# A change to a kernel

A Trainium2 kernel in raw Bass. Each change is traced through the code before it is run; then its result is given, and at the end why.

## The inputs

The reference program's inputs, by name, type and shape:

~~~text
x: float32 [2, 1024, 256]
itok_B_0_63: int32 [2]
itok_B_0_2: int32 [2]
L0_cond_W: float32 [64, 256, 256]
L0_cond_b: float32 [64, 256]
L1_cond_wi: float32 [5, 256, 1024]
L1_cond_wo: float32 [5, 1024, 256]
L1_cond_swi: float32 [2, 256, 1024]
L1_cond_swo: float32 [2, 1024, 256]
L1_cond_g1: float32 [768, 256]
L1_cond_g2: float32 [256, 3]
~~~

## The kernel

This version passes the check below. Parts that the changes do not touch are left out, as marked.

~~~python
from contextlib import ExitStack
import concourse.bass as bass
from concourse import mybir
P = 128
F32 = mybir.dt.float32
F32R = mybir.dt.float32r
I32 = mybir.dt.int32
ALU = mybir.AluOpType
ACT = mybir.ActivationFunctionType
AX = mybir.AxisListType
TOK = 512
DC = 2
# ... lines 13 to 21 stand in the diff
SPLIT = S4 + P
PLAIN = A22 + P
PAIRS = [((0, 0), (0, 1)), ((1, 1), (1, 0)), ((0, 0), (1, 0)), ((1, 1), (0, 1))]
# ... lines 25 to 30 stand in the diff
def build(nc, x_t, cat_w, cat_b, mlp_w, mlp_ids, cat_ids, g1, g2, out_t):
    B, _, _, S = x_t.shape
    D = DC * P
    HALVES = S // TOK
    CATS = cat_w.shape[0]
    BANKS = mlp_w.shape[0]
    EXPERTS = BANKS - SHARED
    assert B == 2 and HALVES == 2
    with ExitStack() as ctx:
        def sb(name, shape, dt=F32, within=ctx):
            return within.enter_context(nc.sbuf_tensor(name, shape, dt))
        def psum(name):
            return ctx.enter_context(nc.psum_tensor(name, [P, TOK], F32))
        def sem(name):
            return ctx.enter_context(nc.semaphore(name))
        x1 = sb("x1", [P, B, HALVES, DC, TOK])
        part_hi = sb("part_hi", [P, len(PARTS), TOK], F32R)
        part_lo = sb("part_lo", [P, len(PARTS), TOK], F32R)
        t_raw = sb("t_raw", [P, 4, TOK])
        t_hi = sb("t_hi", [P, 2, 4, TOK], F32R)
        t_lo = sb("t_lo", [P, 2, 4, TOK], F32R)
        staged = sb("staged", [P, 2, RAW])
        m_hi = sb("m_hi", [P, SLOTS, SPLIT], F32R)
        m_lo = sb("m_lo", [P, SLOTS, SPLIT], F32R)
        kept = sb("kept", [P, 3, TOK])
        g1_sb = sb("g1_sb", [P, 3 * DC, D])
        g2_sb = sb("g2_sb", [P, DC, 3])
        bias = sb("bias", [P, B, DC])
        ones = sb("ones", [P, P])
        gate_part = sb("gate_part", [P, B, D])
        gate_h = sb("gate_h", [P, B * DC])
        logit_half = sb("logit_half", [P, B, 3])
        logit_part = sb("logit_part", [P, B, 3])
        neg_max = sb("neg_max", [P, B])
        exps = sb("exps", [P, B, 3])
# ... lines 66 to 71 stand in the diff
            w_raw = sb("w_raw", [P, B, DC * D], F32, early)
            w_hi = sb("w_hi", [P, B, DC * D], F32R, early)
            w_lo = sb("w_lo", [P, B, DC * D], F32R, early)
        y = sb("y", [P, KEPT, 2, DC * TOK])
        h_hi = sb("h_hi", [P, 2, 4, TOK], F32R)
        h_lo = sb("h_lo", [P, 2, 4, TOK], F32R)
        acc = [[psum(f"acc{s}{d}") for d in range(DC)] for s in range(2)]
        chain = psum("chain")
        left = psum("left")
        right = psum("right")
# ... lines 82 to 90 stand in the diff
        x_first_hi = sem("x_first_hi")
        x_split = [[sem(f"x_split{b}{t}") for t in range(HALVES)] for b in range(B)]
        w_hi_ready = sem("w_hi_ready")
        w_split = [sem(f"w_split{b}") for b in range(B)]
        layer0_done = sem("layer0_done")
        x1_ready = sem("x1_ready")
        part_hi_ready = sem("part_hi_ready")
        part_split = sem("part_split")
        b12_hi_ready = sem("b12_hi_ready")
        b12_split = sem("b12_split")
        t_ready = sem("t_ready")
        t_hi_ready = sem("t_hi_ready")
        t_split = sem("t_split")
        sums_ready = sem("sums_ready")
        m_hi_ready = sem("m_hi_ready")
        m_split = sem("m_split")
        direct_done = sem("direct_done")
        chain_done = sem("chain_done")
        left_done = sem("left_done")
        right_done = sem("right_done")
        kept_ready = sem("kept_ready")
        hidden_ready = sem("hidden_ready")
        h_hi_ready = sem("h_hi_ready")
        h_split = sem("h_split")
        outputs_done = sem("outputs_done")
        y_first = sem("y_first")
        y_second = sem("y_second")
# ... lines 118 to 125 left out
        added = [[sem(f"added{b}{t}") for t in range(HALVES)] for b in range(B)]
        last_added = sem("last_added")
        out_written = sem("out_written")
        def x1_part(b, t, d):
            return x1[:, b, t, d, :]
        def x1_tile(b, t):
            return x1[:, b, t, :, :].rearrange("p d n -> p (d n)")
        def x_part(tensor, b, t, d):
            return tensor[:, b, t, d, :]
        def y_part(q, side, d):
# ... lines 136 to 149 stand in the diff
            return 8 * j + DC * (i + 1)
        def acc_done(q, side, d):
            return 8 * (q * GROUPS + GROUPS - 1) + 4 * side + DC + d + 1
        block = ctx.enter_context(nc.Block())
        @block.sync
# ... lines 155 to 165 stand in the diff
                    bank = bass.ds(mlp, 1)
# ... lines 167 to 176 stand in the diff
            for b in range(B):
                sp.wait_ge(added[b][0], 3)
                sp.dma_start(out_t[b, :, :, 0:TOK], x1[:, b, 0, :, :]).then_inc(out_written, 16)
            for n, (b, t) in enumerate(PAIRS[PASSES[-1][1]]):
                for d in range(DC):
                    sp.wait_ge(last_added, n * DC + d + 1)
                    sp.dma_start(out_t[b, :, d, t * TOK:(t + 1) * TOK], x1_part(b, t, d)).then_inc(out_written, 16)
            sp.wait_ge(out_written, 16 * (B + 2 * DC))
        @block.gpsimd
# ... lines 186 to 211 stand in the diff
                if pair:
                    pool.wait_ge(t_split, 4 * pair)
                subtract(t1, x1_part(c, u, 0), x1_part(b, t, 0)).then_inc(t_ready, 1)
                pool.wait_ge(t_ready, 4 * pair + 1)
                subtract(t2, x1_part(c, u, 1), t1).then_inc(t_ready, 1)
                subtract(t3, x1_part(c, u, 1), x1_part(c, u, 0)).then_inc(t_ready, 1)
                pool.wait_ge(t_ready, 4 * pair + 2)
                subtract(t4, x1_part(b, t, 1), t2).then_inc(t_ready, 1)
            def split_sums(pair):
# ... lines 221 to 237 stand in the diff
                    pool.wait_ge(x1_ready, 8)
                    pair_sums(pair)
                if j in (4, 7, 11):
# ... lines 241 to 257 stand in the diff
                nc.scalar.copy(part_hi[:, n, :], x1_part(b, t, d)).then_inc(part_hi_ready, 1)
            def keep(j, n):
                act.wait_ge(chain_done, before(j, 4) + n + 1)
                if j > DIRECT:
                    act.wait_ge(hidden_ready, before(j, 3))
                nc.scalar.copy(kept[:, n, :], chain[:]).then_inc(kept_ready, 1)
            def hidden_hi(j, i):
# ... lines 265 to 271 stand in the diff
                    act.wait_ge(hidden_ready, before(j, 3) + {0: 1, 2: 2, 3: 3}[i])
                nc.scalar.activation(h_hi[:, j % 2, i, :], hidden[i][:], ACT.Relu).then_inc(h_hi_ready, 1)
            def t_hi_of(pair, i):
                if pair >= 2:
# ... lines 276 to 328 stand in the diff
                for pair, first in ((1, 2), (2, 5), (3, 9)):
                    if j in (first, first + 1):
                        for n in range((j - first) * 2, (j - first) * 2 + 2):
                            t_hi_of(pair, n)
                if j == 4 * GROUPS + 3:
                    act.wait_ge(logits_done, 1)
                    act.wait_ge(neg_max_ready, 1)
                    for b in range(B):
                        nc.scalar.activation(exps[:, b, :], left[:, 8 + b * 3:11 + b * 3], ACT.Exp, bias=neg_max[:, b:b + 1],
                                             accum_out=exp_sum[:, b:b + 1]).then_inc(exps_ready, 1)
        @block.vector
        def _(dve):
            def subtract(out, a, b):
                return nc.vector.tensor_tensor(out, a, b, ALU.subtract)
            def make_x1(b, t, d):
                dve.wait_ge(layer0_done, b * 4 + t * DC + d + 1)
                nc.vector.scalar_tensor_tensor(out=x1_part(b, t, d), in0=acc[t][d][:], scalar=bias[:, b, d:d + 1],
                                               in1=x1_part(b, t, d), op0=ALU.add, op1=ALU.add).then_inc(x1_ready, 1)
            def part_lo_of(n):
# ... lines 348 to 354 stand in the diff
            def add_kept(out, product, n):
                nc.vector.tensor_tensor(out[:], product[:], kept[:, n, :], ALU.add).then_inc(hidden_ready, 1)
            def gate_partial(q):
                kind, pair = PASSES[q]
                for side, (b, t) in enumerate(PAIRS[pair]):
                    if t:
                        continue
                    for d in range(DC):
                        row = g1_sb[:, kind * DC + d, :]
                        first_token = y[:, q, side, d * TOK:d * TOK + 1]
                        if side == 0:
                            dve.wait_ge(y_first, q * DC + d + 1)
                        else:
                            dve.wait_ge(y_second, q * DC + d + 1)
# ... lines 369 to 371 left out
                        else:
                            dve.wait_ge(gate_sums, gate_count[0])
                            nc.vector.scalar_tensor_tensor(out=gate_part[:, b, :], in0=row, scalar=first_token,
                                                           in1=gate_part[:, b, :], op0=ALU.mult, op1=ALU.add
# ... lines 376 to 378 left out
            def gate_logits():
                dve.wait_ge(gate_hidden_done, 1)
                nc.vector.tensor_scalar(gate_h[:], left[:, 0:B * DC], 0.0, None, ALU.max).then_inc(gate_steps, 1)
# ... lines 382 to 385 left out
                for b in range(B):
                    dve.wait_ge(gate_steps, b + 2)
                    nc.vector.scalar_tensor_tensor(out=logit_part[:, b, :], in0=g2_sb[:, 1, :],
                                                   scalar=gate_h[:, b * DC + 1:b * DC + 2], in1=logit_half[:, b, :],
                                                   op0=ALU.mult, op1=ALU.add).then_inc(gate_steps, 1)
            def gate_max():
                dve.wait_ge(logits_done, 1)
                nc.vector.tensor_reduce(neg_max[:], left[:, 8:8 + B * 3].rearrange("p (b k) -> p b k", b=B), AX.X, ALU.max,
# ... lines 394 to 401 left out
            def add_tile(q, side):
                kind, pair = PASSES[q]
                b, t = PAIRS[pair][side]
                if kind and t == 0:
                    dve.wait_ge(added[b][t], kind)
                nc.vector.scalar_tensor_tensor(out=x1_tile(b, t), in0=y[:, q, side, :], scalar=mix[:, b, kind:kind + 1],
                                               in1=x1_tile(b, t), op0=ALU.mult, op1=ALU.add).then_inc(added[b][t], 1)
            def add_acc(q, side, d):
                kind, pair = PASSES[q]
                b, t = PAIRS[pair][side]
                dve.wait_ge(outputs_done, acc_done(q, side, d))
                if kind == 1:
                    dve.wait_ge(added[b][t], 1)
                else:
                    dve.wait_ge(added[b][t], 2 + d)
# ... lines 417 to 434 stand in the diff
            part_lo_of(1)
            make_x1(0, 1, 0)
            make_x1(0, 1, 1)
# ... lines 438 to 479 stand in the diff
                if j % GROUPS == 1 and 0 <= q < KEPT:
                    gate_partial(q)
                if j == KEPT * GROUPS + 2:
                    gate_logits()
                if j == KEPT * GROUPS + 3:
                    gate_max()
                    gate_softmax()
                    add_tile(0, 1)
                    add_tile(1, 0)
                if j == KEPT * GROUPS + 5:
                    add_tile(0, 0)
                    add_tile(1, 1)
                if j == KEPT * GROUPS + 6:
                    add_tile(2, 0)
                    add_tile(2, 1)
                if j == KEPT * GROUPS + 7:
                    add_tile(3, 0)
                    add_tile(3, 1)
            for side in range(2):
                for d in range(DC):
                    add_acc(len(PASSES) - 1, side, d)
        @block.tensor
        def _(pe):
            def three(out, w, at, slot, hi, lo, start, stop):
                for n, (half, moving) in enumerate(((m_hi, hi), (m_hi, lo), (m_lo, hi))):
                    last = nc.tensor.matmul(out[:], half[:, slot, at:at + P], moving, start=(start and n == 0),
# ... lines 506 to 543 stand in the diff
                else:
                    moving = (t_sum(1, 0), part(2))
                three(hidden[i], m_hi, blocks[0], slot, *moving[0], True, False)
                three(hidden[i], m_hi, blocks[1], slot, *moving[1], False, True).then_inc(direct_done, 1)
            def product(j, n):
                q = j // GROUPS
                pair = PASSES[q][1]
                alpha, beta = PAIRS[pair]
# ... lines 552 to 559 stand in the diff
                if n == 2:
                    if j == KEPT * GROUPS + 3:
                        pe.wait_ge(gate_steps, 1)
                    if j == KEPT * GROUPS + 4:
                        pe.wait_ge(neg_max_ready, 1)
                        pe.wait_ge(exps_ready, B)
                    three(left, m_hi, A12, slot, *part(part_no(alpha, 1)), True, True).then_inc(left_done, 1)
# ... lines 567 to 577 stand in the diff
                        pe.wait_ge(t_split, 4 * pair + 3)
                    pe.wait_ge(kept_ready, before(j, 3) + 2)
                    three(chain, m_hi, S3, slot, *t_sum(pair, 2), False, True).then_inc(chain_done, 1)
                if n == 4:
                    if new_pair:
                        pe.wait_ge(t_split, 4 * pair + 4)
                    pe.wait_ge(kept_ready, before(j, 3) + 3)
                    three(chain, m_hi, A22, slot, *t_sum(pair, 3), False, True).then_inc(chain_done, 1)
                if n == 3:
# ... lines 587 to 600 stand in the diff
                    elif q <= KEPT:
                        pe.wait_ge((y_first, y_second)[side], (q - 1) * DC + d + 1)
                    else:
                        b, t = PAIRS[PASSES[q][1]][side]
                        pe.wait_ge(added[b][t], 2 + d)
                last = three(acc[side][d], m_hi, WO + f * D + d * P, j % SLOTS,
                             h_hi[:, j % 2, i, :], h_lo[:, j % 2, i, :], first, final)
                last.then_inc(outputs_done, 1)
# ... lines 609 to 633 stand in the diff
                product(j, 6)
                product(j, 5)
                output(j - 1, 1)
                product(j, 7)
                output(j - 1, 2)
                output(j - 1, 3)
                if j == KEPT * GROUPS + 2:
                    pe.wait_ge(h_split, 4 * j + NTH[0])
                    pe.wait_ge(gate_sums, 12)
                    for b in range(B):
                        for d in range(DC):
                            last = nc.tensor.matmul(left[:, b * DC + d:b * DC + d + 1], gate_part[:, b, d * P:(d + 1) * P],
                                                    ones[:, 0:1], start=True, stop=True)
                    last.then_inc(gate_hidden_done, 1)
                if j == KEPT * GROUPS + 3:
                    pe.wait_ge(h_split, 4 * j + NTH[0])
                    pe.wait_ge(gate_steps, 1 + 2 * B)
                    nc.tensor.matmul(left[:, 8:8 + B * 3], ones[:], logit_part[:].rearrange("p b k -> p (b k)"),
# ... lines 652 to 654 left out
                for u in range(4, 8):
                    output(j - 1, u)
            for u in range(8):
                output(N - 1, u)
def kernel(x, itok_B_0_63, itok_B_0_2, L0_cond_W, L0_cond_b, L1_cond_wi, L1_cond_wo, L1_cond_swi, L1_cond_swo,
           L1_cond_g1, L1_cond_g2):
    import numpy as np
    import concourse.bacc as bacc
    from concourse.bass_utils import run_bass_kernel_spmd
    B, S, D = x.shape
    E, _, F = L1_cond_wi.shape
    K = F // (2 * P)
    def feature_major(a, axis):
        a = np.asarray(a)
        return np.swapaxes(a.reshape(*a.shape[:axis], -1, P, *a.shape[axis + 1:]), axis, axis + 1)
    wi = np.concatenate([np.asarray(L1_cond_wi), np.asarray(L1_cond_swi)])
    wo = np.concatenate([np.asarray(L1_cond_wo), np.asarray(L1_cond_swo)])
# ... lines 672 to 678 stand in the diff
        "cat_b": feature_major(L0_cond_b, 1),
        "mlp_w": mlp_w,
        "mlp_ids": np.asarray(itok_B_0_2)[None],
        "cat_ids": np.asarray(itok_B_0_63)[None],
        "g1": feature_major(L1_cond_g1, 0),
        "g2": feature_major(L1_cond_g2, 0),
    }
    arrays = {name: np.ascontiguousarray(a) for name, a in arrays.items()}
    nc = bacc.Bacc("TRN2", target_bir_lowering=False, num_devices=1)
# ... lines 688 to 693 left out
    return np.ascontiguousarray(got.transpose(0, 3, 2, 1)).reshape(B, S, D)
~~~

## The check

Each version is built for the chip and then run in the instruction-level simulator with its race detector on. The run must end, and the outputs must be finite and agree with the reference within bounds. A version can fail by a data race, a semaphore race, a deadlock, NaN or inf, wrong values, a read of memory that it has not written, or a refusal by the build. The simulator fills memory that was never written with NaN and refuses most reads of bytes that still belong to an earlier tile.

## Change 1, to the kernel above

~~~diff
--- before.py
+++ after.py
@@ -13,9 +13,9 @@
 SHARED = 2
 GROUPS = 4
 DIRECT = 2
-WARMUP = 18
+WARMUP = 16
 SLOTS = 3
-RAW_A21, RAW_WO, RAW_A11, RAW_A12, RAW_A22, RAW_S = 0, 128, 640, 768, 896, 1024
+RAW_A21, RAW_S = 896, 1024
 RAW = RAW_S + 4 * P
 WO, A11, A12, A22, S1, S2, S3, S4 = 0, 512, 640, 768, 896, 1024, 1152, 1280
 A21 = S1
@@ -25,6 +25,7 @@
 PASSES = [(0, 0), (0, 1), (1, 2), (2, 2), (1, 3), (2, 3)]
 KEPT = 4
 N = len(PASSES) * GROUPS
+PAD = 40
 PARTS = [(0, 0, 0), (0, 0, 1), (0, 1, 1), (1, 1, 0), (1, 1, 1), (1, 0, 1)]
 ORDER = [0, 2, 1, 3]
 NTH = [1, 3, 2, 4]
@@ -66,6 +67,8 @@
         exp_sum = sb("exp_sum", [P, B])
         inv_sum = sb("inv_sum", [P, B])
         mix = sb("mix", [P, B, 3])
+        table = sb("table", [P, 1])
+        sb("fill", [P, PAD])
         with ExitStack() as early:
             x_hi = sb("x_hi", [P, B, HALVES, DC, TOK], F32R, early)
             x_lo = sb("x_lo", [P, B, HALVES, DC, TOK], F32R, early)
@@ -82,9 +85,10 @@
         corner = psum("corner")
         hidden = [left, chain, corner, right]
         x_loaded = [[[sem(f"x_loaded{b}{t}{d}") for d in range(DC)] for t in range(HALVES)] for b in range(B)]
-        w_loaded = [sem(f"w_loaded{b}") for b in range(B)]
-        bias_loaded = sem("bias_loaded")
+        w_loaded = [[sem(f"w_loaded{b}{d}") for d in range(DC)] for b in range(B)]
+        bias_loaded = [sem(f"bias_loaded{b}") for b in range(B)]
         staged_loaded = [sem(f"staged_loaded{i}") for i in range(2)]
+        wo_loaded = [sem(f"wo_loaded{i}") for i in range(DIRECT)]
         g_loaded = sem("g_loaded")
         ones_ready = sem("ones_ready")
         x_hi_ready = [sem(f"x_hi_ready{b}") for b in range(B)]
@@ -136,14 +140,23 @@
             return y[:, q, side, d * TOK:(d + 1) * TOK]
         def part_no(tile, d):
             return PARTS.index((*tile, d))
-        def load_x(eng, b):
-            for t in range(HALVES):
-                for d in range(DC):
-                    eng.dma_start(x1_part(b, t, d), x_t[b][:, d, t * TOK:(t + 1) * TOK]).then_inc(x_loaded[b][t][d], 16)
+        def load_x(eng, b, t):
+            for d in range(DC):
+                eng.dma_start(x1_part(b, t, d), x_t[b][:, d, t * TOK:(t + 1) * TOK]).then_inc(x_loaded[b][t][d], 16)
+        def group_weights(bank, j, columns):
+            return mlp_w[bank, j % GROUPS:j % GROUPS + 1, :, columns].rearrange("a k p n -> p (a k n)")
         def load_group(eng, bank, j):
-            eng.dma_start(staged[:, j % 2, 0:RAW_S],
-                          mlp_w[bank, j % GROUPS:j % GROUPS + 1].rearrange("a k p n -> p (a k n)")
-                          ).then_inc(staged_loaded[j % 2], 16)
+            if j < DIRECT:
+                eng.dma_start(staged[:, j % 2, A11:RAW_S], group_weights(bank, j, slice(A11, RAW_S))).then_inc(staged_loaded[j % 2], 16)
+                eng.dma_start(staged[:, j % 2, WO:A11], group_weights(bank, j, slice(WO, A11))).then_inc(wo_loaded[j], 16)
+            else:
+                eng.dma_start(staged[:, j % 2, 0:RAW_S], group_weights(bank, j, slice(0, RAW_S))).then_inc(staged_loaded[j % 2], 16)
+        def nth(j, i):
+            return i + 1 if j < DIRECT else NTH[i]
+        def first_part(j):
+            return j + 1 if j < DIRECT else 2 * j + 1
+        def second_part(j):
+            return DIRECT + j + 1 if j < DIRECT else 2 * j + 2
         def before(j, each):
             return (j - DIRECT) * each
         def tile_used(j, i):
@@ -155,11 +168,11 @@
         def _(sp):
             def load_layer0(b):
                 cat = sp.value_load(cat_ids[0:1, b:b + 1], min_val=0, max_val=CATS - 1)
-                sp.dma_start(w_raw[:, b, :], cat_w[bass.ds(cat, 1)].rearrange("a p d n -> p (a d n)")).then_inc(w_loaded[b], 16)
-                sp.dma_start(bias[:, b, :], cat_b[bass.ds(cat, 1)].rearrange("a p d -> p (a d)")).then_inc(bias_loaded, 16)
+                for d in range(DC):
+                    sp.dma_start(w_raw[:, b, d * D:(d + 1) * D], cat_w[bass.ds(cat, 1), :, d].rearrange("a p n -> p (a n)")
+                                 ).then_inc(w_loaded[b][d], 16)
+                sp.dma_start(bias[:, b, :], cat_b[bass.ds(cat, 1)].rearrange("a p d -> p (a d)")).then_inc(bias_loaded[b], 16)
             load_layer0(0)
-            load_x(sp, 1)
-            load_layer0(1)
             for q, (kind, _) in enumerate(PASSES):
                 if kind == 0:
                     mlp = sp.value_load(mlp_ids[0:1, q:q + 1], min_val=0, max_val=EXPERTS - 1)
@@ -167,10 +180,13 @@
                 else:
                     bank = slice(EXPERTS + kind - 1, EXPERTS + kind)
                 for j in range(q * GROUPS, (q + 1) * GROUPS):
-                    if j < 2:
-                        continue
-                    sp.wait_ge(m_split, 2 * (j - 1))
+                    if j >= 2:
+                        sp.wait_ge(m_split, second_part(j - 2))
                     load_group(sp, bank, j)
+                    if j == 1:
+                        for t in range(HALVES):
+                            load_x(sp, 1, t)
+                        load_layer0(1)
                 if q == 0:
                     sp.dma_start(g1_sb[:], g1).then_inc(g_loaded, 16)
                     sp.dma_start(g2_sb[:], g2).then_inc(g_loaded, 16)
@@ -186,26 +202,26 @@
         def _(pool):
             def subtract(out, a, b):
                 return nc.gpsimd.tensor_tensor(out, a, b, ALU.subtract)
+            def split_first(j, second):
+                at, to = (WO, A11) if second else (A11, RAW_S)
+                pool.wait_ge(m_hi_ready, second_part(j) if second else first_part(j))
+                subtract(m_lo[:, j % SLOTS, at:to], staged[:, j % 2, at:to], m_hi[:, j % SLOTS, at:to].bitcast(F32)).then_inc(m_split, 1)
             def split_group(j):
                 raw = staged[:, j % 2, :]
                 pool.wait_ge(staged_loaded[j % 2], 16 * (j // 2 + 1))
-                a21, a11, a12, a22 = (raw[:, at:at + P] for at in (RAW_A21, RAW_A11, RAW_A12, RAW_A22))
+                a11, a12, a22, a21 = (raw[:, at:at + P] for at in (A11, A12, A22, RAW_A21))
                 s1, s2, s3, s4 = (raw[:, RAW_S + i * P:RAW_S + (i + 1) * P] for i in range(4))
-                if j >= DIRECT:
-                    n = before(j, 4)
-                    nc.gpsimd.tensor_tensor(s1, a21, a22, ALU.add).then_inc(sums_ready, 1)
-                    subtract(s3, a11, a21).then_inc(sums_ready, 1)
-                    pool.wait_ge(sums_ready, n + 1)
-                    subtract(s2, s1, a11).then_inc(sums_ready, 1)
-                    pool.wait_ge(sums_ready, n + 3)
-                    subtract(s4, a12, s2).then_inc(sums_ready, 1)
-                pool.wait_ge(m_hi_ready, 2 * j + 1)
-                subtract(m_lo[:, j % SLOTS, 0:PLAIN], raw[:, RAW_WO:RAW_S], m_hi[:, j % SLOTS, 0:PLAIN].bitcast(F32)).then_inc(m_split, 1)
-                pool.wait_ge(m_hi_ready, 2 * j + 2)
-                if j >= DIRECT:
-                    subtract(m_lo[:, j % SLOTS, S1:SPLIT], raw[:, RAW_S:RAW], m_hi[:, j % SLOTS, S1:SPLIT].bitcast(F32)).then_inc(m_split, 1)
-                else:
-                    subtract(m_lo[:, j % SLOTS, A21:A21 + P], a21, m_hi[:, j % SLOTS, A21:A21 + P].bitcast(F32)).then_inc(m_split, 1)
+                n = before(j, 4)
+                nc.gpsimd.tensor_tensor(s1, a21, a22, ALU.add).then_inc(sums_ready, 1)
+                subtract(s3, a11, a21).then_inc(sums_ready, 1)
+                pool.wait_ge(sums_ready, n + 1)
+                subtract(s2, s1, a11).then_inc(sums_ready, 1)
+                pool.wait_ge(sums_ready, n + 3)
+                subtract(s4, a12, s2).then_inc(sums_ready, 1)
+                pool.wait_ge(m_hi_ready, first_part(j))
+                subtract(m_lo[:, j % SLOTS, 0:PLAIN], raw[:, 0:PLAIN], m_hi[:, j % SLOTS, 0:PLAIN].bitcast(F32)).then_inc(m_split, 1)
+                pool.wait_ge(m_hi_ready, second_part(j))
+                subtract(m_lo[:, j % SLOTS, S1:SPLIT], raw[:, RAW_S:RAW], m_hi[:, j % SLOTS, S1:SPLIT].bitcast(F32)).then_inc(m_split, 1)
             def pair_sums(pair):
                 (b, t), (c, u) = PAIRS[pair]
                 t1, t2, t3, t4 = (t_raw[:, i, :] for i in range(4))
@@ -221,17 +237,16 @@
                 for i in range(4):
                     pool.wait_ge(t_hi_ready, 4 * pair + i + 1)
                     subtract(t_lo[:, pair % 2, i, :], t_raw[:, i, :], t_hi[:, pair % 2, i, :].bitcast(F32)).then_inc(t_split, 1)
-            for t in range(HALVES):
-                for d in range(DC):
-                    pool.wait_ge(x_hi_ready[1], t * DC + d + 1)
-                    subtract(x_part(x_lo, 1, t, d), x1_part(1, t, d), x_part(x_hi, 1, t, d).bitcast(F32)).then_inc(x_split[1][t], 1)
-            pool.wait_ge(w_hi_ready, 2)
-            subtract(w_lo[:, 1, :], w_raw[:, 1, :], w_hi[:, 1, :].bitcast(F32)).then_inc(w_split[1], 1)
-            split_group(0)
-            split_group(1)
+            split_first(0, False)
+            split_first(1, False)
+            for d in range(DC):
+                pool.wait_ge(x_hi_ready[1], d + 1)
+                subtract(x_part(x_lo, 1, 0, d), x1_part(1, 0, d), x_part(x_hi, 1, 0, d).bitcast(F32)).then_inc(x_split[1][0], 1)
+            split_first(0, True)
+            split_first(1, True)
             pool.wait_ge(x1_ready, 4)
             pair_sums(0)
-            for j in range(2, N):
+            for j in range(DIRECT, N):
                 split_group(j)
                 if j in (3, 5, 9):
                     pair = (3, 5, 9).index(j) + 1
@@ -241,17 +256,27 @@
                     split_sums((4, 7, 11).index(j) + 1)
         @block.scalar
         def _(act):
+            def split_first_hi(j, second):
+                at, to = (WO, A11) if second else (A11, RAW_S)
+                if second:
+                    act.wait_ge(wo_loaded[j], 16)
+                else:
+                    act.wait_ge(staged_loaded[j % 2], 16)
+                nc.scalar.copy(m_hi[:, j % SLOTS, at:to], staged[:, j % 2, at:to]).then_inc(m_hi_ready, 1)
             def split_hi(j):
                 if j >= SLOTS:
                     act.wait_ge(outputs_done, tile_used(j - SLOTS, 3))
                 act.wait_ge(staged_loaded[j % 2], 16 * (j // 2 + 1))
-                nc.scalar.copy(m_hi[:, j % SLOTS, 0:PLAIN], staged[:, j % 2, RAW_WO:RAW_S]).then_inc(m_hi_ready, 1)
+                nc.scalar.copy(m_hi[:, j % SLOTS, 0:PLAIN], staged[:, j % 2, 0:PLAIN]).then_inc(m_hi_ready, 1)
             def split_hi_sums(j):
-                if j >= DIRECT:
-                    act.wait_ge(sums_ready, before(j + 1, 4))
-                    nc.scalar.copy(m_hi[:, j % SLOTS, S1:SPLIT], staged[:, j % 2, RAW_S:RAW]).then_inc(m_hi_ready, 1)
-                else:
-                    nc.scalar.copy(m_hi[:, j % SLOTS, A21:A21 + P], staged[:, j % 2, RAW_A21:RAW_A21 + P]).then_inc(m_hi_ready, 1)
+                act.wait_ge(sums_ready, before(j + 1, 4))
+                nc.scalar.copy(m_hi[:, j % SLOTS, S1:SPLIT], staged[:, j % 2, RAW_S:RAW]).then_inc(m_hi_ready, 1)
+            def x_hi_of(b, t, d):
+                act.wait_ge(x_loaded[b][t][d], 16)
+                nc.scalar.copy(x_part(x_hi, b, t, d), x1_part(b, t, d)).then_inc(x_hi_ready[b], 1)
+            def w_hi_of(b, d):
+                act.wait_ge(w_loaded[b][d], 16)
+                nc.scalar.copy(w_hi[:, b, d * D:(d + 1) * D], w_raw[:, b, d * D:(d + 1) * D]).then_inc(w_hi_ready, 1)
             def part_hi_of(n):
                 b, t, d = PARTS[n]
                 act.wait_ge(x1_ready, b * 4 + t * DC + d + 1)
@@ -265,7 +290,7 @@
                 if j >= 2:
                     act.wait_ge(outputs_done, tile_used(j - 2, i))
                 if j < DIRECT:
-                    act.wait_ge(direct_done, 4 * j + NTH[i])
+                    act.wait_ge(direct_done, 4 * j + i + 1)
                 elif i == 1:
                     act.wait_ge(chain_done, before(j, 4) + 4)
                 else:
@@ -276,53 +301,56 @@
                     act.wait_ge(right_done, before((pair - 1) * GROUPS, 2))
                 act.wait_ge(t_ready, 4 * pair + i + 1)
                 nc.scalar.copy(t_hi[:, pair % 2, i, :], t_raw[:, i, :]).then_inc(t_hi_ready, 1)
-            load_x(act, 0)
-            mlp = act.value_load(mlp_ids[0:1, 0:1], min_val=0, max_val=EXPERTS - 1)
-            for j in range(2):
-                load_group(act, bass.ds(mlp, 1), j)
-            for d in range(DC):
-                act.wait_ge(x_loaded[0][1][d], 16)
-                nc.scalar.copy(x_part(x_hi, 0, 1, d), x1_part(0, 1, d)).then_inc(x_hi_ready[0], 1)
-            act.wait_ge(w_loaded[0], 16)
-            nc.scalar.copy(w_hi[:, 0, :], w_raw[:, 0, :]).then_inc(w_hi_ready, 1)
-            for t in range(HALVES):
-                for d in range(DC):
-                    act.wait_ge(x_loaded[1][t][d], 16)
-                    nc.scalar.copy(x_part(x_hi, 1, t, d), x1_part(1, t, d)).then_inc(x_hi_ready[1], 1)
-                part_hi_of(t)
-            act.wait_ge(w_loaded[1], 16)
-            nc.scalar.copy(w_hi[:, 1, :], w_raw[:, 1, :]).then_inc(w_hi_ready, 1)
-            split_hi(0)
-            split_hi_sums(0)
+            load_x(act, 0, 0)
+            act.wait_ge(ones_ready, 1)
+            nc.scalar.activation(table[:], ones[:, 0:1], ACT.Relu)
+            load_x(act, 0, 1)
+            for d in range(DC):
+                w_hi_of(0, d)
+            for d in range(DC):
+                x_hi_of(0, 1, d)
+            split_first_hi(0, False)
+            part_hi_of(0)
+            part_hi_of(1)
             act.wait_ge(x1_ready, 3)
             nc.scalar.copy(t_hi[:, 1, 0, :], x1_part(0, 1, 0)).then_inc(b12_hi_ready, 1)
             part_hi_of(2)
-            for j in range(N):
-                if j < DIRECT:
-                    for i in ORDER:
-                        hidden_hi(j, i)
+            split_first_hi(1, False)
+            hidden_hi(0, 0)
+            x_hi_of(1, 0, 0)
+            hidden_hi(0, 1)
+            x_hi_of(1, 0, 1)
+            hidden_hi(0, 2)
+            split_first_hi(0, True)
+            hidden_hi(0, 3)
+            for d in range(DC):
+                w_hi_of(1, d)
+            split_first_hi(1, True)
+            for d in range(DC):
+                x_hi_of(1, 1, d)
+            for i in range(4):
+                hidden_hi(1, i)
+            for n in range(4):
+                t_hi_of(0, n)
+            split_hi(DIRECT)
+            split_hi_sums(DIRECT)
+            for j in range(DIRECT, N):
+                keep(j, 0)
+                if j + 1 < N:
                     split_hi(j + 1)
+                keep(j, 1)
+                hidden_hi(j, 0)
+                if j + 1 < N:
                     split_hi_sums(j + 1)
-                else:
-                    keep(j, 0)
-                    if j + 1 < N:
-                        split_hi(j + 1)
-                    keep(j, 1)
-                    hidden_hi(j, 0)
-                    if j + 1 < N:
-                        split_hi_sums(j + 1)
-                    keep(j, 2)
-                    hidden_hi(j, 2)
-                    hidden_hi(j, 1)
-                    hidden_hi(j, 3)
+                keep(j, 2)
+                hidden_hi(j, 2)
+                hidden_hi(j, 1)
+                hidden_hi(j, 3)
                 q = j // GROUPS - 1
                 if j % GROUPS == 0 and 0 <= q < KEPT:
                     for d in range(DC):
                         act.wait_ge(outputs_done, acc_done(q, 0, d))
                         nc.scalar.copy(y_part(q, 0, d), acc[0][d][:]).then_inc(y_first, 1)
-                if j == 1:
-                    for n in range(4):
-                        t_hi_of(0, n)
                 if j == 2:
                     for n in range(3, 6):
                         part_hi_of(n)
@@ -348,7 +376,7 @@
                 dve.wait_ge(part_hi_ready, n + 1)
                 subtract(part_lo[:, n, :], x1_part(*PARTS[n]), part_hi[:, n, :].bitcast(F32)).then_inc(part_split, 1)
             def hidden_lo(j, i):
-                dve.wait_ge(h_hi_ready, 4 * j + NTH[i])
+                dve.wait_ge(h_hi_ready, 4 * j + nth(j, i))
                 nc.vector.scalar_tensor_tensor(out=h_lo[:, j % 2, i, :], in0=hidden[i][:], scalar=0.0,
                                                in1=h_hi[:, j % 2, i, :].bitcast(F32), op0=ALU.max, op1=ALU.subtract
                                                ).then_inc(h_split, 1)
@@ -417,18 +445,24 @@
                 nc.vector.scalar_tensor_tensor(out=x1_part(b, t, d), in0=acc[side][d][:], scalar=mix[:, b, kind:kind + 1],
                                                in1=x1_part(b, t, d), op0=ALU.mult, op1=ALU.add
                                                ).then_inc(last_added if kind == 2 else added[b][t], 1)
+            def w_lo_of(b, d):
+                dve.wait_ge(w_hi_ready, b * DC + d + 1)
+                at = slice(d * D, (d + 1) * D)
+                subtract(w_lo[:, b, at], w_raw[:, b, at], w_hi[:, b, at].bitcast(F32)).then_inc(w_split[b], 1)
+            def x_lo_of(b, t, d):
+                dve.wait_ge(x_hi_ready[b], b * t * DC + d + 1)
+                subtract(x_part(x_lo, b, t, d), x1_part(b, t, d), x_part(x_hi, b, t, d).bitcast(F32)).then_inc(x_split[b][t], 1)
             nc.vector.memset(ones[:], 1.0).then_inc(ones_ready, 1)
             for d in range(DC):
                 dve.wait_ge(x_loaded[0][0][d], 16)
                 nc.vector.tensor_copy(x_part(x_hi, 0, 0, d), x1_part(0, 0, d)).then_inc(x_first_hi, 1)
                 dve.wait_ge(x_first_hi, d + 1)
                 subtract(x_part(x_lo, 0, 0, d), x1_part(0, 0, d), x_part(x_hi, 0, 0, d).bitcast(F32)).then_inc(x_split[0][0], 1)
-            dve.wait_ge(w_hi_ready, 1)
-            subtract(w_lo[:, 0, :], w_raw[:, 0, :], w_hi[:, 0, :].bitcast(F32)).then_inc(w_split[0], 1)
-            for d in range(DC):
-                dve.wait_ge(x_hi_ready[0], d + 1)
-                subtract(x_part(x_lo, 0, 1, d), x1_part(0, 1, d), x_part(x_hi, 0, 1, d).bitcast(F32)).then_inc(x_split[0][1], 1)
-            dve.wait_ge(bias_loaded, 32)
+            for d in range(DC):
+                w_lo_of(0, d)
+            for d in range(DC):
+                x_lo_of(0, 1, d)
+            dve.wait_ge(bias_loaded[0], 16)
             make_x1(0, 0, 0)
             make_x1(0, 0, 1)
             part_lo_of(0)
@@ -438,42 +472,47 @@
             dve.wait_ge(b12_hi_ready, 1)
             subtract(t_lo[:, 1, 0, :], x1_part(0, 1, 0), t_hi[:, 1, 0, :].bitcast(F32)).then_inc(b12_split, 1)
             part_lo_of(2)
-            for t in range(HALVES):
-                for d in range(DC):
-                    make_x1(1, t, d)
-            for j in range(N):
+            for i in range(4):
+                hidden_lo(0, i)
+            for d in range(DC):
+                w_lo_of(1, d)
+            for d in range(DC):
+                x_lo_of(1, 1, d)
+            dve.wait_ge(bias_loaded[1], 16)
+            make_x1(1, 0, 0)
+            for i in range(4):
+                hidden_lo(1, i)
+            make_x1(1, 0, 1)
+            make_x1(1, 1, 0)
+            make_x1(1, 1, 1)
+            for i in range(4):
+                dve.wait_ge(t_hi_ready, i + 1)
+                subtract(t_lo[:, 0, i, :], t_raw[:, i, :], t_hi[:, 0, i, :].bitcast(F32)).then_inc(t_split, 1)
+            for j in range(DIRECT, N):
                 q = (j - 1) // GROUPS - 1
-                if j < DIRECT:
-                    for i in ORDER:
-                        hidden_lo(j, i)
-                else:
-                    dve.wait_ge(left_done, before(j, 1) + 1)
-                    dve.wait_ge(kept_ready, before(j, 3) + 1)
-                    add_kept(left, left, 0)
-                    if j % GROUPS == 1 and q >= 0:
-                        for d in range(DC):
-                            if q < KEPT:
-                                dve.wait_ge(outputs_done, acc_done(q, 1, d))
-                                nc.vector.tensor_copy(y_part(q, 1, d), acc[1][d][:]).then_inc(y_second, 1)
-                            else:
-                                add_acc(q, 1, d)
-                    hidden_lo(j, 0)
-                    dve.wait_ge(right_done, before(j, 2) + 1)
-                    dve.wait_ge(kept_ready, before(j, 3) + 3)
-                    add_kept(corner, right, 2)
-                    hidden_lo(j, 2)
-                    if j == KEPT * GROUPS + GROUPS:
-                        add_acc(KEPT, 0, 0)
-                    dve.wait_ge(right_done, before(j, 2) + 2)
-                    add_kept(right, right, 1)
-                    hidden_lo(j, 1)
-                    if j == KEPT * GROUPS + GROUPS:
-                        add_acc(KEPT, 0, 1)
-                    hidden_lo(j, 3)
-                if j == 1:
-                    for i in range(4):
-                        dve.wait_ge(t_hi_ready, i + 1)
-                        subtract(t_lo[:, 0, i, :], t_raw[:, i, :], t_hi[:, 0, i, :].bitcast(F32)).then_inc(t_split, 1)
+                dve.wait_ge(left_done, before(j, 1) + 1)
+                dve.wait_ge(kept_ready, before(j, 3) + 1)
+                add_kept(left, left, 0)
+                if j % GROUPS == 1 and q >= 0:
+                    for d in range(DC):
+                        if q < KEPT:
+                            dve.wait_ge(outputs_done, acc_done(q, 1, d))
+                            nc.vector.tensor_copy(y_part(q, 1, d), acc[1][d][:]).then_inc(y_second, 1)
+                        else:
+                            add_acc(q, 1, d)
+                hidden_lo(j, 0)
+                dve.wait_ge(right_done, before(j, 2) + 1)
+                dve.wait_ge(kept_ready, before(j, 3) + 3)
+                add_kept(corner, right, 2)
+                hidden_lo(j, 2)
+                if j == KEPT * GROUPS + GROUPS:
+                    add_acc(KEPT, 0, 0)
+                dve.wait_ge(right_done, before(j, 2) + 2)
+                add_kept(right, right, 1)
+                hidden_lo(j, 1)
+                if j == KEPT * GROUPS + GROUPS:
+                    add_acc(KEPT, 0, 1)
+                hidden_lo(j, 3)
                 if j == 2:
                     for n in range(3, 6):
                         part_lo_of(n)
@@ -506,38 +545,35 @@
                                             stop=(stop and n == 2), skip_group_check=True)
                 return last
             def layer0(b, t, d):
-                passes = [(w_hi, x, i) for i in range(DC) for x in (x_hi, x_lo)] + [(w_lo, x_hi, i) for i in range(DC)]
-                for n, (w, x, i) in enumerate(passes):
-                    if t == d == n == 0:
-                        pe.wait_ge(w_hi_ready, b + 1)
-                    if d == 0 and w is w_hi and x is x_hi:
-                        pe.wait_ge(x_split[b][t], i + 1)
-                    if t == d == 0 and n == 2 * DC:
-                        pe.wait_ge(w_split[b], 1)
-                    if b and n == 0:
-                        pe.wait_ge(x1_ready, t * DC + d + 1)
+                for i in range(DC):
                     at = i * D + d * P
-                    last = nc.tensor.matmul(acc[t][d][:], w[:, b, at:at + P], x_part(x, b, t, i),
-                                            start=(n == 0), stop=(n == len(passes) - 1))
+                    for n, (w, x) in enumerate(((w_hi, x_hi), (w_hi, x_lo), (w_lo, x_hi))):
+                        if t == d == n == 0:
+                            pe.wait_ge(w_hi_ready, b * DC + i + 1)
+                        if d == n == 0:
+                            pe.wait_ge(x_split[b][t], i + 1)
+                        if t == d == 0 and n == 2:
+                            pe.wait_ge(w_split[b], i + 1)
+                        if b and i == n == 0:
+                            pe.wait_ge(x1_ready, t * DC + d + 1)
+                        last = nc.tensor.matmul(acc[t][d][:], w[:, b, at:at + P], x_part(x, b, t, i),
+                                                start=(i == n == 0), stop=(i == DC - 1 and n == 2))
                 last.then_inc(layer0_done, 1)
             def part(n):
                 return part_hi[:, n, :], part_lo[:, n, :]
             def t_sum(pair, i):
                 return t_hi[:, pair % 2, i, :], t_lo[:, pair % 2, i, :]
             def direct(j, i):
-                alpha, beta = PAIRS[0]
                 slot = j % SLOTS
                 if i == 0:
-                    pe.wait_ge(m_split, 2 * j + 1)
-                    if j == 0:
-                        pe.wait_ge(part_split, 2)
-                if i == 2:
-                    pe.wait_ge(m_split, 2 * j + 2)
-                    if j == 0:
-                        pe.wait_ge(part_split, 3)
-                        pe.wait_ge(b12_split, 1)
+                    pe.wait_ge(m_split, first_part(j))
+                if j == i == 0:
+                    pe.wait_ge(part_split, 2)
+                if j == 0 and i == 2:
+                    pe.wait_ge(b12_split, 1)
+                    pe.wait_ge(part_split, 3)
                 if j:
-                    pe.wait_ge(h_split, 4 * (j - 1) + NTH[i])
+                    pe.wait_ge(h_split, 4 * (j - 1) + nth(j - 1, i))
                 blocks = (A11, A12) if i in (0, 3) else (A21, A22)
                 if i < 2:
                     moving = (part(0), part(1))
@@ -552,8 +588,8 @@
                 new_pair = j % GROUPS == 0 or j == DIRECT
                 slot = j % SLOTS
                 if n == 1:
-                    pe.wait_ge(m_split, 2 * j + 1)
-                    pe.wait_ge(h_split, 4 * (j - 1) + NTH[1])
+                    pe.wait_ge(m_split, first_part(j))
+                    pe.wait_ge(h_split, 4 * (j - 1) + nth(j - 1, 1))
                     if new_pair:
                         pe.wait_ge(part_split, 1 + max(part_no(alpha, 0), part_no(alpha, 1), part_no(beta, 1)))
                     three(chain, m_hi, A11, slot, *part(part_no(alpha, 0)), True, True).then_inc(chain_done, 1)
@@ -567,11 +603,11 @@
                 if n == 6:
                     if new_pair:
                         pe.wait_ge(t_split, 4 * pair + 2)
-                    pe.wait_ge(m_split, 2 * j + 2)
+                    pe.wait_ge(m_split, second_part(j))
                     pe.wait_ge(kept_ready, before(j, 3) + 1)
                     three(chain, m_hi, S2, slot, *t_sum(pair, 1), False, True).then_inc(chain_done, 1)
                 if n == 5:
-                    pe.wait_ge(h_split, 4 * (j - 1) + NTH[3])
+                    pe.wait_ge(h_split, 4 * (j - 1) + nth(j - 1, 3))
                     three(right, m_hi, S1, slot, *t_sum(pair, 0), True, True).then_inc(right_done, 1)
                 if n == 7:
                     if new_pair:
@@ -587,14 +623,14 @@
                     pe.wait_ge(hidden_ready, before(j, 3) + 2)
                     three(right, m_hi, S4, slot, *part(part_no(beta, 1)), False, True).then_inc(right_done, 1)
             def output(j, u):
-                if j < 0:
-                    return
                 i, d = u // DC, u % DC
                 side, f = i // 2, (0, 1, 1, 0)[i]
                 q = j // GROUPS
                 first, final = j % GROUPS == 0 and i in (0, 2), j % GROUPS == GROUPS - 1 and i in (1, 3)
                 if d == 0:
-                    pe.wait_ge(h_split, 4 * j + NTH[i])
+                    pe.wait_ge(h_split, 4 * j + nth(j, i))
+                if u == 0 and j < DIRECT:
+                    pe.wait_ge(m_split, second_part(j))
                 if first:
                     if q == 0:
                         pe.wait_ge(x1_ready, 4 + side * DC + d + 1)
@@ -609,25 +645,18 @@
             pe.wait_ge(ones_ready, 1)
             for _ in range(WARMUP):
                 nc.tensor.matmul(left[:, 0:P], ones[:], ones[:], start=True, stop=True)
-            for b in range(B):
+            def layer0_of(b):
                 for t in range(HALVES):
                     for d in range(DC):
                         layer0(b, t, d)
-            for j in range(N):
-                if j < DIRECT:
-                    direct(j, 0)
-                    output(j - 1, 0)
-                    direct(j, 2)
-                    output(j - 1, 1)
-                    output(j - 1, 2)
-                    direct(j, 1)
-                    output(j - 1, 3)
-                    output(j - 1, 4)
-                    direct(j, 3)
-                    output(j - 1, 5)
-                    output(j - 1, 6)
-                    output(j - 1, 7)
-                    continue
+            layer0_of(0)
+            for j in range(DIRECT):
+                for i in range(4):
+                    direct(j, i)
+            layer0_of(1)
+            for u in range(8):
+                output(0, u)
+            for j in range(DIRECT, N):
                 product(j, 1)
                 product(j, 2)
                 output(j - 1, 0)
@@ -672,7 +701,7 @@
     n = len(wi)
     wi = wi.reshape(n, DC, P, K, 2, P).transpose(0, 3, 4, 1, 2, 5)
     wo = wo.reshape(n, K, 2, P, D).transpose(0, 1, 3, 2, 4).reshape(n, K, P, 2 * D)
-    mlp_w = np.concatenate([wi[:, :, 1, 0], wo, wi[:, :, 0, 0], wi[:, :, 0, 1], wi[:, :, 1, 1]], axis=-1)
+    mlp_w = np.concatenate([wo, wi[:, :, 0, 0], wi[:, :, 0, 1], wi[:, :, 1, 1], wi[:, :, 1, 0]], axis=-1)
     arrays = {
         "x_t": np.asarray(x).reshape(B, S, DC, P).transpose(0, 3, 2, 1),
         "cat_w": feature_major(L0_cond_W, 1),
~~~

### Trace

1. The hunks in order.
   - Constants: `WARMUP` becomes 16, the staged layout puts `RAW_A21` at 896, and `PAD = 40` is added.
   - Buffers: new `table` [P,1] and `fill` [P,40]. The `early` block is unchanged.
   - Semaphores: `w_loaded` per (b,d), `bias_loaded` per b, new `wo_loaded`.
   - Helpers: `load_group` is split in two for j<2; `nth`, `first_part` and `second_part` are new.
   - SP queue: layer-0 weights load as d halves, and batch 1 loads after group 1.
   - Pool: `split_first`, with only the batch-1, half-0 `x_lo`.
   - ACT: a new prologue in which `hidden_hi(0, i)` and `hidden_hi(1, i)` interleave with batch-1 splits.
   - DVE: `w_lo_of`, `x_lo_of`, and `hidden_lo(0, i)` ahead of the batch-1 work.
   - PE: `layer0_of(0)`, direct groups 0 and 1, `layer0_of(1)`, `output(0, u)`, then the loop from 2.
   - Host: column order of `mlp_w`.

2. Host layout. The new order is wo 512, then A11, A12, A22, A21 at 512, 640, 768, 896. These match `A11, A12, A22` and `RAW_A21 = 896`, and A21 = S1 = 896, so the direct copy of columns 512..1024 lands on the right slots. A [P,1] `table` read from `ones` after `ones_ready` is legal on ScalarE, and nothing reads `table`. This closes.

3. `m_hi_ready` and `m_split` counts. ACT order is (0,False), (1,False), (0,True), (1,True). `first_part(0)=1`, `first_part(1)=2`, `second_part(0)=3`, `second_part(1)=4`; for j=2 they are 5 and 6, and for j=23 they are 47 and 48. Pool issues its splits in the same order. SP waits at j=2 for `second_part(0)=3` and at j=3 for 4, so a staged buffer is reused after both halves are split. This closes.

4. `x_hi_ready`. For b=0, ACT increments twice, for t=1; `x_lo_of(0,1,d)` waits for 1 and 2. For b=1, ACT goes (0,0), (0,1), (1,0), (1,1); Pool waits for 1, 2 and `x_lo_of(1,1,d)` for 3, 4. `w_hi_ready` goes 1..4 in the order b*DC+d+1. These counts agree.

5. Deadlock question: does the new interleaving form a cycle? ACT `hidden_hi(0,0)` needs `direct_done` 1, which needs `m_split` 1 and `part_split` 2. Those come from Pool's first split and from `part_lo_of(0)`, `part_lo_of(1)`, which precede it. `direct(1,0)` needs `h_split` 1 from `hidden_lo(0,0)`. `layer0_of(1)` needs `w_hi_ready` 3, which ACT gives after `hidden_hi(0,3)` and hence after `direct(0,3)`, earlier on PE. `hidden_hi(1,i)` needs the directs that stand before `layer0_of(1)`. DVE reaches `make_x1(1,0,0)` with `layer0_done` 5, and `hidden_lo(1,i)` follows. For acc[0][1] in batch 1, PE waits `x1_ready` 2, already reached. `output(0,0)` waits `x1_ready` 5 and `m_split` 3. No cycle appears.

6. Lifetimes. `x_hi`, `x_lo`, `w_raw`, `w_hi`, `w_lo` live in `early`, which closes before `y`, `h_hi` and `h_lo` are allocated. The old PE order finished both batches of layer 0 before any direct product, so h could not be written before the early buffers were dead. That order is gone. Does h overlap anything that batch 1 still uses?

7. Bytes per partition from the start of the early region.
   - `x_hi`: 2·2·2·512·4 = 16384, at 0..16384. `x_lo`: 16384..32768.
   - `w_raw`: 2·512·4 = 4096, at 32768..36864, with batch 1 at 34816..36864.
   - `w_hi`: 36864..40960, with batch 1 at 38912..40960.
   - `w_lo`: 40960..45056, with batch 1 at 43008..45056.
   - `y`: 4·2·1024·4 = 32768, at 0..32768.
   - `h_hi`: 2·4·512·4 = 16384, at 32768..49152. `h_lo`: 49152..65536.

   Each `h_hi` tile is 2048 bytes. (0,1) is at 34816..36864, exactly `w_raw[:, 1]`. (0,3) is at 38912..40960, exactly `w_hi[:, 1]`. (1,1) is at 43008..45056, exactly `w_lo[:, 1]`.

8. Could the allocator have kept them apart? The large persistent tensors are x1 16384, parts 24576, t 8192+32768, staged 12288, m 33792, kept 6144 and g1 6144, which is 140288. The small ones are g2 24, bias 16, ones 512, gate_part 2048, eight more 136, table 4 and fill 160, which is 2900. The sum is 143188; with 65536 it is 208724, under the roughly 208 KiB that the Trainium skill's SBUF page gives as usable, by about 4,000 bytes. Growth is 164 bytes before padding, so the space fits. Keeping 45056 early bytes separate would need 253780, which does not fit. Reuse is therefore forced, and with one contiguous hole y and h fill it in order.

9. Ordering on `w_raw[:, 1]`. SP issues `sp.dma_start(w_raw[:, b, d * D:(d + 1) * D], ...)` for b=1 after group 1's load, with no wait on any compute. ACT runs `hidden_hi(0, 1)`, whose waits are `direct_done` 2 and nothing on `w_loaded[1]`. The wait `act.wait_ge(w_loaded[b][d], 16)` for b=1 comes in `w_hi_of(1, d)`, after `hidden_hi(0, 3)`. ACT's earlier waits on `x_loaded[1][0][0]` concern other DMAs. PE's path to `direct_done` 2 goes through batch 0 and group weights only. So the DMA write and the ACT write to 34816..36864 are unordered.

10. Either order of those two writes also spoils data. If the DMA lands first, `w_hi_of(1, d)` reads relu values as weights; if it lands last, `output(0, u)` for i=1 reads weights as h. Next, `w_hi_of(1, d)` overwrites `h_hi` (0,3), which `output(0, 6)` and `output(0, 7)` read after `layer0_of(1)`. DVE's `hidden_lo(0, 1)` and `hidden_lo(0, 3)` read the same bytes too.

11. The batch-0 overlaps close: `h_hi` (0,0) over `w_raw[:, 0]`, (0,2) over `w_hi[:, 0]` and (1,0) over `w_lo[:, 0]` come after `direct_done`, which follows `layer0_of(0)` on PE and, through `w_split[0]`, the DVE reads.

12. Forecast: the schedule's counts hold and space fits, but h_hi aliases batch-1 weights that are still being loaded and used. The first fault met is the unordered pair of writes, SP's DMA into `w_raw[:, 1]` and ACT's `h_hi` (0,1). It is present on every schedule, and wrong values would follow behind it. A data race is the expected report.

Verdict before the run: it fails with a data race (chance of passing: 4 in 100).

### Result

The version failed with a data race.

~~~text
RaceCondition: Single-core race (core 0)
WRITE(h_hi) without proper synchronization with prior op WRITE(w_raw) that updates w_loaded10 to 16, but this WRITE only waited on w_loaded10 >= 0. The prior op is SDMA packets on HWDGE queue of SP (qSPDynamicHW) engines 0,1,2,3,4,5,6,7,8,9,10,11,12,13,14,15 (#11 on engine 0).
Prior Instruction I-130 :  SP DMACopy out=[dt.float32@w_raw_set+512:[[1024, 128], [1, 256]], R64[SP_bcreg0_lo:SP_bcreg0_hi]] in=[dt.float32@cat_w_set:R[SP_tmp_128][[512, 128], [1, 256]], R64[SP_bcreg0_lo:SP_bcreg0_hi]] queue=qSPDynamicHW mode=Copy oob_is_err=True cce_op=AluOpType.bypass single_packet=False ant_dge_precooked=True  update:S[w_loaded10]+=16
Current Instruction I-581 : ACT Activation wait:S[direct_done]>=2 out=[dt.float32r@h_hi_set+512:[[4096, 128], [1, 512]]] in=[dt.float32@chain_set:[[512, 128], [1, 512]], 0, 1, 0] func=ActivationFunctionType.Relu  update:S[h_hi_ready]++1
~~~

## Trying a fix

Trace steps 7 and 9 already found this fault: I-130 is SP's DMA into `w_raw[:, 1]` at +512 words, raising `w_loaded10`; I-581 is ACT's `h_hi` (0,1) at +512, waiting only on `direct_done` 2. A repair must keep every batch-1 early tensor under `y`, leaving only batch-0 tensors under `h_hi`; added waits would not save the weights.

~~~diff
--- before.py
+++ after.py
@@ -71,9 +71,11 @@
         sb("fill", [P, PAD])
         with ExitStack() as early:
-            x_hi = sb("x_hi", [P, B, HALVES, DC, TOK], F32R, early)
-            x_lo = sb("x_lo", [P, B, HALVES, DC, TOK], F32R, early)
             w_raw = sb("w_raw", [P, B, DC * D], F32, early)
             w_hi = sb("w_hi", [P, B, DC * D], F32R, early)
             w_lo = sb("w_lo", [P, B, DC * D], F32R, early)
+            x_hi, x_lo = {}, {}
+            for b in reversed(range(B)):
+                x_hi[b] = sb(f"x_hi{b}", [P, HALVES, DC, TOK], F32R, early)
+                x_lo[b] = sb(f"x_lo{b}", [P, HALVES, DC, TOK], F32R, early)
         y = sb("y", [P, KEPT, 2, DC * TOK])
         h_hi = sb("h_hi", [P, 2, 4, TOK], F32R)
@@ -136,5 +138,5 @@
             return x1[:, b, t, :, :].rearrange("p d n -> p (d n)")
         def x_part(tensor, b, t, d):
-            return tensor[:, b, t, d, :]
+            return tensor[b][:, t, d, :]
         def y_part(q, side, d):
             return y[:, q, side, d * TOK:(d + 1) * TOK]
~~~

The weights take bytes 0 to 12288 and batch 1's x splits end at 28672, all under `y`, whose writes follow all of layer 0. Only batch 0's splits, 28672 to 45056, reach `h_hi` at 32768, and `direct_done` orders those reads first. The total stays 208724 bytes. The risks are an allocator that places the smaller tensors differently and a later fault hidden so far; the counts recounted here hold, so a pass is likely. Chance of passing: 88 in 100.

The patched version passed the check.

The pass confirms the new layout for every batch-1 tensor in the simulator; the patched version was not run on a chip. It cures the fault by placement, adds no wait and gives up no printed part of the change. The first try's "must keep every batch-1 early tensor under `y`" is too strong: keeping them off the bytes of the `h_hi` and `h_lo` tiles written before `layer0_of(1)` ends is enough, if every write of whatever else reuses their bytes is ordered after every write and read of them there.

## Why change 1 failed

A write into reused bytes must be ordered after every write of the earlier tensor on those bytes, by DMA or by an engine, and after every read of it there. The Trainium skill's architecture page calls unsynchronised access to the same memory a real hazard. In the starting kernel, PE ran both layer-0 batches before any direct product, which protected the reuse. A chip would be harmed: either order destroys weights or hidden values.

The trace in hindsight. The forecast was right. Step 9 decided it, on the aliasing found in steps 6 and 7. Step 8's "y and h fill it in order" was an inference about placement, which the message's matching offsets support. Step 10's further fault, `w_hi_of(1, d)` overwriting `h_hi` (0,3), was not reported, since the run stopped at the first error. The patched version does not have it: `h_hi` now overlaps only batch 0's `x_hi` and `x_lo`, whose last reads stand in `layer0_of(0)`, before the direct products.

To carry over. When a reorder starts writing a buffer before an earlier phase has ended, compute which scoped tensors it reuses the bytes of, and check that each such write is ordered, directly or through other waits, after every write of them on those bytes, by DMA or by an engine, and after every read.
